# A change to a kernel

A Trainium2 kernel in raw Bass for eight cores. Each change is traced through the code before it is run; then its result is given, and at the end why.

## The inputs

From the reference program:

~~~python
kernel_name = 'mk_conv_preact_d4_conv_nchw128_921e75'
~~~

The reference program's inputs, by name, type and shape, before any split over the cores:

~~~text
x: float32 [4, 128, 128, 128]
L0_conv_ln_w: float32 [128]
L0_conv_ln_b: float32 [128]
L0_conv_W_in: float32 [512, 128]
L0_conv_conv_w: float32 [256, 4]
L0_conv_conv_b: float32 [256]
L0_conv_W_xproj: float32 [40, 256]
L0_conv_W_dt: float32 [256, 8]
L0_conv_b_dt: float32 [256]
L0_conv_A_log: float32 [256, 16]
L0_conv_D: float32 [256]
L0_conv_W_out: float32 [128, 256]
L1_conv_w_kg: float32 [36, 32, 3, 3]
L1_conv_b_kg: float32 [36]
L1_conv_w_pw: float32 [128, 32, 1, 1]
L1_conv_b_pw: float32 [128]
L2_conv_weight: float32 [8, 128, 128, 3, 3]
L2_conv_bias_e: float32 [8, 128]
L2_conv_fc_w: float32 [8, 128]
L2_conv_fc_b: float32 [8]
L2_conv_se_w1: float32 [16, 128]
L2_conv_se_w2: float32 [128, 16]
L3_conv_weight: float32 [128, 128, 3, 3]
L3_conv_conv_bias: float32 [128]
L3_conv_bias: float32 [1]
~~~

## The kernel

This version passes the check below. Parts that the changes do not touch are left out, as marked.

~~~python
from contextlib import ExitStack
import numpy as np
import concourse.bass as bass
from concourse import mybir
from concourse.bass import ds
F32 = mybir.dt.float32
F32R = mybir.dt.float32r
ALU = mybir.AluOpType
ACT = mybir.ActivationFunctionType
CORES = 8
BATCH, C, H, W = 4, 128, 128, 128
ROWS = 4
T = ROWS * W
TILES = H // ROWS
SPLIT = CORES // BATCH
OWN = TILES // SPLIT
HALVES = 2
DS = 16
D_CONV = 4
QUADS = 4
STATES = 4
GROUPS = DS // STATES
UNITS = HALVES * GROUPS
NUNITS = UNITS * TILES
X_BUFS, DA_BANKS, ZS_BUFS, U_BUFS = 5, 3, 3, 2
# ... lines 26 to 33 stand in the diff
KERNELS = 4 * TAPS
MODES = 16
RING, SPECTRUM_RING = 2, 4
BC_BANKS = 4
WINS1, W2_AT, W3_AT, CONV_AT = 3, 6, 6, 5
DFT_LAG, KEEP_LAG, NORM_LEAD = 2, 3, 2
WINDOW_AT = OWN + 4, OWN + 5
BY_COLUMNS_AT, LOW_AT, JOIN_AT, REST_AT = (4, 5, 6), 0, (1, 3), 6
PADW = W + 2
LN_EXP = "natural_log_exp_and_others"
SILU = "silu_and_others"
# ... lines 45 to 51 stand in the diff
def steps():
    return range(FIRST, LAST + 1)
def tile_at(w, stage):
    t, left = divmod(w - AT[stage], UNITS)
    return t if left == 0 and 0 <= t < TILES else None
# ... lines 57 to 66 stand in the diff
    return POOLED[n]
def vectored(n):
    return VECTORED[n]
def c_spread(g, n):
    return sum(on_pool(UNITS * t + g) or on_pool(UNITS * t + GROUPS + g) for t in range(n))
def held(q):
    return q % UNITS == UNITS - 1
def due(q):
    return q + 2 if on_pool(q) or held(q) else q + 1
def shape_tables():
    f = np.float64
    eye = np.eye(C, dtype=f)
    mean = np.full((C, C), 1.0 / C)
    group = np.kron(np.eye(C // 4), np.full((4, 4), 0.25))
    state_sel = np.zeros((C, DS))
    for n in range(DS):
        state_sel[C_ROW + STATES * (n % STATES) + n // STATES, n] = 1.0
    sum_sel = np.kron(np.eye(C // QUADS), np.ones((STATES, 1)))
    kernel_sel = np.zeros((C, KERNELS))
    for m in range(KERNELS):
        kernel_sel[m, m] = kernel_sel[64 + m, m] = 1.0
    shift_sel = np.zeros((C, 3, C))
    for kx in range(3):
        for m in range(KERNELS):
            shift_sel[KERNELS * kx + m, kx, m] = shift_sel[KERNELS * kx + m, kx, 64 + m] = 1.0
    two_pi = 2 * np.pi / W
    w, fr, hh = np.arange(W), np.arange(MODES), np.arange(H)
    fw = np.zeros((W, MODES, 2))
    fw[:, :, 0], fw[:, :, 1] = np.cos(two_pi * np.outer(w, fr)), -np.sin(two_pi * np.outer(w, fr))
    cos_h, sin_h = np.cos(two_pi * np.outer(hh, fr)), np.sin(two_pi * np.outer(hh, fr))
    fh = np.stack([np.stack([cos_h, -sin_h], 1), np.stack([sin_h, cos_h], 1)], 1)
    rot = np.zeros((2, 2, MODES, 2, MODES))
    for axis, phase in ((0, fr[None, :] + 0 * fr[:, None]), (1, fr[:, None] + 0 * fr[None, :])):
        for r in range(2):
            rot[axis, 0, :, r, :] = np.cos(two_pi * phase)
            rot[axis, 1, :, r, :] = (1, -1)[r] * np.sin(two_pi * phase)
    ta = np.zeros((4, 2, MODES, TILES, ROWS, 4, 2))
    for fy in range(4):
        c, s = (np.transpose(v.reshape(TILES, ROWS, MODES), (2, 0, 1)) for v in (cos_h, sin_h))
        ta[fy, 0, :, :, :, fy, 0], ta[fy, 1, :, :, :, fy, 0] = c, -s
        ta[fy, 0, :, :, :, fy, 1], ta[fy, 1, :, :, :, fy, 1] = s, c
    tb = np.zeros((4, ROWS, 4, 2, ROWS, W))
# ... lines 109 to 117 left out
        "t_shift_sel": shift_sel,
        "t_fw": fw.reshape(W, 32), "t_fh": fh.reshape(H, 64), "t_rot": rot.reshape(1, -1),
        "t_ta": ta.reshape(C, TILES * 32), "t_tb": np.stack([tb[:, :, 0], -tb[:, :, 1]], 1).reshape(C, T),
    }
def build(nc, io, out):
    ctx = ExitStack()
    with ctx:
        def sb(name, shape, dt=F32):
            return ctx.enter_context(nc.sbuf_tensor(name, shape, dt))
        def sem(name):
            return ctx.enter_context(nc.semaphore(name))
        xres = sb("xres", [C, (H + 2) * W])
        square = sb("square", [C, 4 * C])
        ident, center, meanmat, groupmat = (square[:, C * k:C * (k + 1)] for k in range(4))
        c_sel = sb("c_sel", [C, GROUPS, C])
        sum_sel = sb("sum_sel", [C, C // QUADS])
        hl = [sb(f"hl{p}", [C, T], F32R) for p in range(2)]
        w_c = sb("w_c", [C, D_CONV, HALVES * C])
        w_z = sb("w_z", [C, HALVES * C])
        w_x = sb("w_x", [C, HALVES, C])
        w_dt = sb("w_dt", [C, HALVES, C])
        w_out = sb("w_out", [C, HALVES, C])
        w_skip = sb("w_skip", [C, HALVES, C])
        a_neg = sb("a_neg", [C, UNITS * QUADS])
        state = sb("state", [C, UNITS * QUADS])
        cols = sb("cols", [C, 64])
        (ln_w, ln_b, eps_gn, b_kg, b_pw, b_e, b_l3, b_one) = (cols[:, k:k + 1] for k in range(8))
        x_bias, z_bias, conv_b, row_on, d_skip = (cols[:, 8 + 2 * k:10 + 2 * k] for k in range(5))
        dt_one, cen_bias = row_on[:, 0:1], row_on[:, 1:2]
        gmean, grstd, dmean, gvar, se, avg, se_mid, se_exp, glog, spare, gshift = (
            cols[:, 18 + k:19 + k] for k in range(11))
        mv = cols[:, 30:32]
        neg_mean, neg_dmean, totals = cols[:, 56:57], cols[:, 57:58], cols[:, 58:60]
        conv_w = cols[:, 32:40].rearrange("p (h k) -> p h k", h=HALVES)
        w_sum, u_bias = (cols[:, lo:lo + 8].rearrange("p (k h) -> p k h", h=HALVES) for lo in (40, 48))
        ones = sb("ones", [C, 1])
        stats = sb("stats", [C, TILES, 6])
        tile_sums = sb("tile_sums", [C, 2, TILES])
        def carve(tensor):
            at = [0]
            def take(n):
                at[0] += n
# ... lines 160 to 166 stand in the diff
        def quads(n):
            return take(QUADS * n).rearrange("p (d t) -> p d t", d=QUADS)
        chain = [quads(T) for _ in range(X_BUFS)]
        delta_rep, du_rep = ([quads(T) for _ in range(HALVES)] for _ in range(2))
        b_sb = [take(T) for _ in range(GROUPS)]
        c_sb = {g: take(T) for g in (1, 2)}
        u, zs = [halves() for _ in range(U_BUFS)], [halves() for _ in range(ZS_BUFS)]
        delta, tmp = halves(), halves()
        du = tmp
# ... lines 176 to 182 stand in the diff
        arena = sb("arena", [C, 24324 + ROWS * PAIRS - RING * TAPS * T])
        take = carve(arena)
        take_early = carve(w_c.rearrange("p k c -> p (k c)"))
        kernel_sel = take_early(KERNELS)
        w_kg, shift_sel = (take_early(3 * C).rearrange("p (k m) -> p k m", k=3) for _ in range(2))
        w_pw = take_early(C)
        w2 = take(TAPS * C).rearrange("p (k o) -> p k o", k=TAPS)
        w3 = take(TAPS * C).rearrange("p (k o) -> p k o", k=TAPS)
        se_w1, se_w2 = take(C), take(C)
        tab_a = take(OWN * 32)
        tab_b = take(T)
        fw, fh, rot = take(2 * MODES), take(4 * MODES), take(4 * T)
        win = [take(6 * PADW).rearrange("p (r w) -> p r w", r=6) for _ in range(2)]
        out_buf = [take(T) for _ in range(2)]
        over = take(2 * T)
        gated = [over[:, T * k:T * (k + 1)] for k in range(2)]
        win.append(over[:, 0:6 * PADW].rearrange("p (r w) -> p r w", r=6))
        dft_flat = take(TILES * C)
        w_half = [dft_flat[:, 0:TAPS * C].rearrange("p (k o) -> p k o", k=TAPS), w2]
        w_mid = [v.rearrange("p (k o) -> p k o", k=6) for v in (
            dft_flat[:, TAPS * C:(TAPS + 6) * C], w_c.rearrange("p k c -> p (k c)")[:, 0:6 * C])]
        w_parts = []
        for w, mid in zip((w2, w3), w_mid):
            outer = w.rearrange("p (y x) o -> p x y o", x=3)
            w_parts.append([outer[:, 0], outer[:, 2], mid[:, 0:3, :], mid[:, 3:6, :]])
        dft_wt = dft_flat.rearrange("p (f c) -> p f c", f=2 * MODES)
        rot_tmp = gated[0]
        lower_half = take(1)
        mid2 = take(ROWS * PAIRS).rearrange("p (r j) -> p r j", r=ROWS)
        o_t = take(T).rearrange("p (j k) -> p j k", j=4)
        ta = [take(32) for _ in range(2)]
        low = [take(C) for _ in range(2)]
        w_hl = [sb(f"w_hl{k}", [C, 3 * len(PRODUCTS), C], F32R) for k in range(2)]
        tap_sel = w_hl[0][:, 0:TAPS, :]
        SIZE = len(PRODUCTS) * WIN_ROWS * PAIRS
        def transformed(flat):
            return flat.rearrange("p (c r j) -> p c r j", c=len(PRODUCTS), r=WIN_ROWS)
        v_parts = [sb(f"v_part{k}", [C, SIZE], F32R)[:, :] for k in range(2)]
        by_column = [v[:, 0:ROWS * PADW].rearrange("p (r w) -> p r w", r=ROWS) for v in v_parts]
        shift_rounded = v_parts[0][:, ROWS * PADW:ROWS * PADW + 3 * C].rearrange("p (k m) -> p k m", k=3)
        with nc.sbuf_tensor("over", [C, RING * TAPS * T], F32) as over:
            prods = [over[:, TAPS * T * p:TAPS * T * (p + 1)].rearrange("p (k t) -> p k t", k=TAPS) for p in range(2)]
# ... lines 225 to 232 left out
        bank = [ctx.enter_context(nc.psum_tensor(f"bank{k}", [C, T], F32)) for k in range(8)]
        work0, work1 = bank[0], bank[1]
        da_ps, c_ps, mid_ps, y_ps = bank[0:DA_BANKS], bank[3], bank[4:6], bank[6:8]
# ... lines 236 to 238 left out
        names = """weights_in kernels_in late_in prep_pool prep_dve prep_pe prep_act
# ... lines 240 to 242 left out
            sp_ready delta_ready du_ready skip_done cbc_ready drive_ready da_ready ct_ps ct_ready ht_ready tprod_ready
# ... lines 244 to 251 left out
        S = {n: sem(n) for n in names}
        x_first = [sem(f"x_first{k}") for k in range(8)]
        delta_in, du_in = ([sem(f"{n}_in{h}") for h in range(HALVES)] for n in ("delta", "du"))
        b_in, c_in = [sem(f"b_in{g}") for g in range(GROUPS)], {g: sem(f"c_in{g}") for g in c_sb}
        stored = [sem(f"stored{p}") for p in range(2)]
        def px(i, rows=ROWS, up=0):
            return xres[:, ds(W * (1 - up) + T * i, rows * W)]
# ... lines 259 to 279 left out
        rep_done, spread_done = 16 * QUADS, 16 * STATES
        block = ctx.enter_context(nc.Block())
        @block.sync
        def _(sp):
# ... lines 284 to 290 left out
            def replicate(t, h, src, dst, signal):
                for d in range(QUADS):
                    part = src[32 * d:32 * (d + 1), h, :].unsqueeze(1).broadcast_to([32, STATES, T])
                    sp.dma_start(dst[h][:, d, :], part).then_inc(signal[h], 16)
            def spread(dst, t, row, signal):
                for s in range(STATES):
                    part = dts[t % 2][row + STATES * s:row + STATES * s + 1, :].unsqueeze(1).broadcast_to([1, 32, T])
                    sp.dma_start(dst[s::STATES, :], part).then_inc(signal, 16)
            for w in steps():
                for g in range(GROUPS):
                    t = tile_at(w, f"b{g}")
                    if t is not None:
                        sp.wait_ge(S["dts_ready"], t + 1)
                        if t:
                            sp.wait_ge(S["drive_ready"], UNITS * (t - 1) + GROUPS + g + 1)
                        spread(b_sb[g], t, B_ROW + g, b_in[g])
                for g in c_sb:
                    t = tile_at(w, f"c{g}")
                    if t is not None and c_spread(g, t + 1) > c_spread(g, t):
                        sp.wait_ge(S["dts_ready"], t + 1)
                        if t:
                            sp.wait_ge(S["pprod_ready"], pooled(UNITS * (t - 1) + GROUPS + g + 1))
                        spread(c_sb[g], t, C_ROW + g, c_in[g])
                for h in range(HALVES):
                    t = tile_at(w, f"rep{h}")
                    if t is not None:
                        sp.wait_ge(S["delta_ready"], t + 1)
                        if t:
                            sp.wait_ge(S["da_ready"], QUADS * (UNITS * (t - 1) + GROUPS * (h + 1)))
                        replicate(t, h, delta, delta_rep, delta_in)
                        sp.wait_ge(S["du_ready"], t + 1)
                        if t:
                            sp.wait_ge(S["drive_ready"], UNITS * (t - 1) + GROUPS * (h + 1))
                        replicate(t, h, du, du_rep, du_in)
            sp.wait_ge(S["xc_ready"], HALVES * TILES)
            for dst, src in kernels:
                sp.dma_start(dst, src).then_inc(S["kernels_in"], 16)
            sp.wait_ge(S["x0_upd"], TILES)
            for dst, src in late:
                sp.dma_start(dst, src).then_inc(S["late_in"], 16)
            for i in range(TILES):
                sp.wait_ge(S["dftw_ready"], i + 1)
                sp.dma_start(dft_wt[ROWS * i:ROWS * (i + 1), :, :], dft_w[:, i, :]).then_inc(S["dftt_ready"], 16)
            def store(i, p, seen, left):
                sp.wait_ge(S["out_ready"], i + 1)
                sp.dma_start(out[:, T * i:T * (i + 1)], out_buf[p]).then_inc(stored[p], 16)
            tiles(store, OWN)
            for p in range(2):
                sp.wait_ge(stored[p], 16 * (OWN // 2))
        @block.tensor
        def _(pe):
            def mm(dst, lhs, rhs, start=True, stop=True):
                return pe.matmul(dst, lhs, rhs, start=start, stop=stop)
            pe.wait_ge(S["weights_in"], loaded)
            for k in range(4):
                last_mm = mm(bank[2][:, k:k + 1], w_in_raw[:, C * k:C * (k + 1)], ln_b)
            last_mm.then_inc(S["prep_pe"], 1)
            def group_norm(layer):
                s = layer + 1
                pe.wait_ge(S["mv_ready"], s)
                mm(work0[:, 0:1], groupmat, mv[:, 0:1]).then_inc(S["gmean_ps"], 1)
                pe.wait_ge(S["gvar_ready"], s)
                mm(work1[:, 0:1], groupmat, gvar).then_inc(S["gvar_ps"], 1)
            group_norm(0)
            pe.wait_ge(S["center_ready"], 1)
            mm(work1[:, 1:2], center, gmean).then_inc(S["cenb_ps"], 1)
            pe.wait_ge(S["prep_dve"], D_CONV + 2)
            pe.wait_ge(S["prep_pool"], 3)
            def bcast_c(q):
                t, k = divmod(q, UNITS)
# ... lines 361 to 368 stand in the diff
                if t:
                    pe.wait_ge(S["gate_done"], HALVES * (t - 1) + h + 1)
                mm(y_ps[h][:, :], w_skip[:, h, :], u[t % U_BUFS][:, h, :], stop=False).then_inc(S["skip_done"], 1)
            def sums(q):
                h, n = divmod(q % UNITS, GROUPS)
                if on_pool(q):
                    pe.wait_ge(S["pprod_ready"], pooled(q + 1))
                else:
                    pe.wait_ge(S["prod_ready"], vectored(q + 1))
                for d in range(QUADS):
                    m = mm(y_ps[h][32 * d:32 * (d + 1), :], sum_sel[:, :], chain[q % X_BUFS][:, d, :],
                           start=False, stop=(n == GROUPS - 1))
                m.then_inc(S["sums_done"], 1)
            def turn_rates(t):
                pe.wait_ge(S["dts_ready"], t + 1)
# ... lines 384 to 409 stand in the diff
                pe.wait_ge(S["xn_ready"], t + 1)
                if t and h == 1:
                    pe.wait_ge(S["ct_ready"], t)
                for k in range(D_CONV):
                    m = mm(mid_ps[h][:, :], w_c[:, k, C * h:C * (h + 1)], xn[:, k:k + T],
                           start=(k == 0), stop=(k == D_CONV - 1))
                m.then_inc(S["xc_ready"], 1)
            for w in steps():
                t = tile_at(w, "silu")
                if t is not None:
                    for n, h in enumerate((1, 0)):
                        pe.wait_ge(S["u_ready"], HALVES * t + n + 1)
                        mm(mid_ps[h][:, :], w_z[:, C * h:C * (h + 1)], xn[:, D_CONV - 1:]).then_inc(S["z_ready"], 1)
                t = tile_at(w, "turn")
                if t is not None:
                    turn_rates(t)
# ... lines 426 to 435 stand in the diff
                    turned_sums(q, 3)
                for q in (w - 2, w - 1):
                    if unit(q) is not None and not on_act(q) and due(q) == w:
                        sums(q)
                for h in range(HALVES):
                    t = tile_at(w, f"skip{h}")
                    if t is not None:
                        skip(t, h)
# ... lines 444 to 450 stand in the diff
                        turned_sums(q, b)
                t = tile_at(w, "project")
                if t is not None:
                    pe.wait_ge(S["gate_done"], HALVES * (t + 1))
                    pe.wait_ge(S["delta_ready"], min(t + 3, TILES))
                    pe.wait_ge(S["ct_ready"], min(t + 2, TILES))
                    mm(mid_ps[1][:, :], ident, px(t), stop=False)
                    for h in range(HALVES):
                        m = mm(mid_ps[1][:, :], w_out[:, h, :], zs[t % ZS_BUFS][:, h, :], start=False, stop=(h == 1))
                    m.then_inc(S["proj_ready"], 1)
                t = tile_at(w, "norm_in")
                if t is not None:
                    if t:
                        pe.wait_ge(S["delta_ready"], t)
                    mm(mid_ps[0][:, :], center, px(t)).then_inc(S["cen_ready"], 1)
                t = tile_at(w, "variance")
                if t is not None:
                    pe.wait_ge(S["sq_ready"], t + 1)
                    if t >= 3:
                        pe.wait_ge(S["x0_upd"], t - 2)
                    mm(mid_ps[1][:, :], meanmat, sq).then_inc(S["var_ready"], 1)
                for h in range(HALVES):
                    t = tile_at(w, f"xc{h}")
                    if t is not None:
                        convolved(t, h)
                t = tile_at(w, "xdbl")
                if t is not None:
                    pe.wait_ge(S["zs_ready"], HALVES * t + 1)
                    for h in range(HALVES):
                        m = mm(mid_ps[1][:, :], w_x[:, h, :], u[t % U_BUFS][:, h, :], start=(h == 0), stop=(h == 1))
                    m.then_inc(S["xdbl_ready"], 1)
                t = tile_at(w, "dt")
                if t is not None:
                    pe.wait_ge(S["zs_ready"], HALVES * (t + 1))
                    pe.wait_ge(S["dts_ready"], t + 1)
# ... lines 486 to 492 stand in the diff
            def by_columns(t, ky):
                if ky == 0:
                    pe.wait_ge(S["win1"], t + 1)
                m = mm(bank[2][:, :].rearrange("p (r w) -> p r w", r=ROWS), w_kg[:, ky, :],
                       win[t % WINS1][:, ky:ky + ROWS, 1:W + 1], start=(ky == 0), stop=(ky == 2))
                if ky == 2:
                    m.then_inc(S["bycol_ps"], 1)
            def join_columns(t, part):
                pe.wait_ge(S["byhigh_ready" if part == 0 else "bylow_ready"], t + 1)
                for kx in range(3):
                    m = mm(bank[3][:, :].rearrange("p (r w) -> p r w", r=ROWS), shift_rounded[:, kx, :],
                           by_column[part][:, :, kx:kx + W], start=(part == 0 and kx == 0), stop=(part == 1 and kx == 2))
                if part == 1:
                    m.then_inc(S["kern_ready"], 1)
            def pointwise(t, p):
                pe.wait_ge(S["x1_upd"], t + 1)
                mm(bank[p][:, :], w_pw[:, :], prods[p][:, TAPS - 1, :], stop=False)
                pe.wait_ge(S["sump_ready"], t + 1)
                mm(bank[p][:, :], w_pw[:, :], prods[p][:, 0, :], start=False).then_inc(S["pw_ready"], 1)
            def pointwise_tap(t, p, k):
                if k == 0:
                    pe.wait_ge(S["x1_upd"], t + 1)
                pe.wait_ge(S["prod1_ready"], TAPS * t + k + 1 + BC_BANKS)
                m = mm(bank[p][:, :], w_pw[:, :], prods[p][:, k, :], start=(k == 0), stop=(k == TAPS - 1))
                if k == TAPS - 1:
                    m.then_inc(S["pw_ready"], 1)
            for ky in range(3):
                by_columns(0, ky)
            pe.wait_ge(S["selectors"], 1)
            for part in range(2):
                join_columns(0, part)
            for ky in range(3):
                by_columns(1, ky)
            def tile1(t, p, seen, left):
                for k in range(TAPS):
                    if k == 0:
                        pe.wait_ge(S["kl_ready"], t + 1)
                    pe.wait_ge(S["prod1_ready"], TAPS * t + k + 1)
                    mm(bank[4 + (TAPS * t + k) % BC_BANKS][:, :], tap_sel[:, k, :], hl[p][:, :]).then_inc(S["bc_ready"], 1)
                    if not left and k >= BC_BANKS:
                        pointwise_tap(t, p, k - BC_BANKS)
                    if left and k in JOIN_AT:
                        join_columns(t + 1, JOIN_AT.index(k))
                    if left == 2 and k in BY_COLUMNS_AT:
                        by_columns(t + 2, BY_COLUMNS_AT.index(k))
# ... lines 538 to 545 left out
            mm(work0[:, 0:1], se_w1, avg).then_inc(S["se1_ps"], 1)
            pe.wait_ge(S["se1_ready"], 1)
            mm(work1[:, 0:1], se_w2, se_mid).then_inc(S["se2_ps"], 1)
            def conv(t, p, layer, stop=True):
# ... lines 550 to 552 left out
                for c in range(len(PRODUCTS)):
                    dst = conv_ps[layer][p][c // 2][:, ROWS * PAIRS * (c % 2):ROWS * PAIRS * (c % 2 + 1)]
                    for ky in range(3):
                        for w_part, x_part in ((0, 0), (0, 1), (1, 0)):
                            m = mm(dst.rearrange("p (r j) -> p r j", r=ROWS), w_hl[w_part][:, 3 * c + ky, :],
# ... lines 558 to 566 left out
            def turn_rows(t):
# ... lines 568 to 574 left out
                for r in range(ROWS):
                    m = pe.transpose(bank[k][:, W * r:W * (r + 1)], g_norm[k][:, W * r:W * (r + 1)], ident)
                m.then_inc(S["rowt_ps"], 1)
            def dft_rows(t):
# ... lines 579 to 582 left out
                for r in range(ROWS):
                    m = mm(bank[4 + k][32 * r:32 * (r + 1), 0:C], fw, row_t[k][:, W * r:W * (r + 1)])
# ... lines 585 to 591 left out
            for fy in range(MODES):
                mm(work0[:, 32 * fy:32 * (fy + 1)], dft_wt[:, 2 * fy, :], fh[:, 0:32], stop=False)
                m = mm(work0[:, 32 * fy:32 * (fy + 1)], dft_wt[:, 2 * fy + 1, :], fh[:, 32:64], start=False)
# ... lines 595 to 598 left out
            for k in range(TAPS):
# ... lines 600 to 602 left out
                for j in range(4):
                    m = mm(o_ps[j][:, 0:C], x_tap[:, k, C * j:C * (j + 1)], w3[:, k, :],
                           start=(k == 0), stop=(k == TAPS - 1))
            m.then_inc(S["o_ps"], 1)
            def low_rows(t, p):
                pe.wait_ge(S["ta_ready"], t + 1)
                for j in range(4):
                    m = mm(low_ps[p][32 * j:32 * (j + 1), 0:C], ta[p], o_t[:, j, :])
                m.then_inc(S["low_ps"], 1)
            pe.wait_ge(S["o_ready"], 1)
            low_rows(0, 0)
            def tile3(t, p, seen, left):
                if seen == 2:
                    conv(t, p, 3, False)
                if left:
                    low_rows(t + 1, 1 - p)
                pe.wait_ge(S["low_ready"], t + 1)
                mm(conv_ps[3][p][0][:, :], low[p], tab_b, start=False).then_inc(S["conv3_ready"], 1)
            tiles(tile3, OWN)
        @block.scalar
        def _(act):
            act.wait_ge(S["prep_pool"], 1)
            for dst, src in loads:
                act.dma_start(dst, src).then_inc(S["weights_in"], 16)
            act.preload_act_table_set(LN_EXP)
            act.wait_ge(S["weights_in"], loaded)
            act.activation(a_neg[:, :], a_neg[:, :], ACT.Exp).then_inc(S["prep_act"], 1)
            def group_norm(layer):
                s = layer + 1
                act.wait_ge(S["gvar_ps"], s)
                act.activation(glog, work1[:, 0:1], ACT.Ln, bias=eps_gn).then_inc(S["glog_ready"], 1)
                act.wait_ge(S["glog_ready"], s)
                act.activation(grstd, glog, ACT.Exp, scale=-0.5).then_inc(S["grstd_ready"], 1)
            group_norm(0)
            act.wait_ge(S["prep_dve"], D_CONV + 2)
            act.wait_ge(S["prep_pool"], 3)
            def save(q):
                k = q % UNITS
                act.wait_ge(S["scan_ready"], QUADS * (q + 1))
                act.activation(state[:, QUADS * k:QUADS * (k + 1)].unsqueeze(2),
                               chain[q % X_BUFS][:, :, T - 1:T], ACT.Copy).then_inc(S["st_saved"], 1)
            def decay(i):
                q, d = divmod(i, QUADS)
                t, k = divmod(q, UNITS)
                h = k // GROUPS
                act.wait_ge(delta_in[h], rep_done * (t + 1))
                if i >= DA_BANKS:
                    act.wait_ge(S["scan_ready"], i - DA_BANKS + 1)
# ... lines 651 to 663 stand in the diff
                if t >= U_BUFS:
                    act.wait_ge(S["skip_done"], HALVES * (t - U_BUFS + 1))
                    act.wait_ge(S["du_ready"], t - U_BUFS + 1)
                for n, h in enumerate((1, 0)):
                    act.wait_ge(S["xc_ready"], HALVES * t + n + 1)
                    first = D_CONV - 1 if t == 0 else 0
                    for c in range(first):
                        act.activation(u[t % U_BUFS][:, h, c:c + 1], mid_ps[h][:, c:c + 1], ACT.Silu,
                                       bias=u_bias[:, c, h:h + 1])
                    act.activation(u[t % U_BUFS][:, h, first:T], mid_ps[h][:, first:T], ACT.Silu,
                                   bias=u_bias[:, D_CONV - 1, h:h + 1]).then_inc(S["u_ready"], 1)
                if t >= ZS_BUFS:
                    act.wait_ge(S["proj_ready"], t - ZS_BUFS + 1)
                for n, h in enumerate((1, 0)):
                    act.wait_ge(S["z_ready"], HALVES * t + n + 1)
                    act.activation(zs[t % ZS_BUFS][:, h, :], mid_ps[h][:, :], ACT.Silu,
                                   bias=z_bias[:, h:h + 1]).then_inc(S["zs_ready"], 1)
                act.preload_act_table_set(LN_EXP)
            def after_decay(w, n):
                t = tile_at(w, "norm_in")
                if t is not None and n == 0 and t:
                    act.wait_ge(S["xn_ready"], t)
                    act.wait_ge(S["z_ready"], HALVES * t)
                    act.activation(xn[:, 0:D_CONV - 1], xn[:, T:T + D_CONV - 1], ACT.Copy).then_inc(S["hist_done"], 1)
                if t is not None and n == 3:
                    act.wait_ge(S["cenb_ready"], 1)
                    act.wait_ge(S["cen_ready"], t + 1)
                    act.activation(sq, mid_ps[0][:, :], ACT.Square, bias=cen_bias).then_inc(S["sq_ready"], 1)
                t = tile_at(w, "variance")
                if t is not None and n == 1:
                    act.wait_ge(S["var_ready"], t + 1)
                    act.activation(rs, mid_ps[1][:, :], ACT.Ln, bias=eps_gn).then_inc(S["lnv_ready"], 1)
                if t is not None and n == 2:
                    act.wait_ge(S["lnv_ready"], t + 1)
                    act.activation(rs, rs, ACT.Exp, scale=-0.5).then_inc(S["rs_ready"], 1)
                t = tile_at(w, "xdbl")
                if t is not None and n == 1:
                    act.wait_ge(S["xdbl_ready"], t + 1)
                    if t >= 2:
                        act.wait_ge(S["cbc_ready"], vectored(UNITS * (t - 1)))
                        for signal in b_in:
                            act.wait_ge(signal, spread_done * (t - 1))
                        for g in c_sb:
                            if c_spread(g, t - 1):
                                act.wait_ge(c_in[g], spread_done * c_spread(g, t - 1))
                    act.activation(dts[t % 2], mid_ps[1][:, :], ACT.Identity, bias=dt_one).then_inc(S["dts_ready"], 1)
# ... lines 710 to 721 stand in the diff
                t = tile_at(w, "stats")
                if t is not None and n == 2:
                    keep_squares(t)
                t = tile_at(w, "dt")
                if t is not None and n < HALVES:
                    if t:
                        act.wait_ge(du_in[n], rep_done * t)
                    act.wait_ge(S["dt_ready"], HALVES * t + n + 1)
                    act.activation(tmp[:, n, :], mid_ps[n][:, :], ACT.Exp).then_inc(S["exp_done"], 1)
                if t is not None and n == 2:
                    act.wait_ge(S["exp_done"], HALVES * (t + 1))
                    act.activation(tmp, tmp, ACT.Ln, bias=1.0).then_inc(S["sp_ready"], 1)
            def keep_sum(t):
                act.wait_ge(S["proj_ready"], t + 1)
                act.activation(px(t), mid_ps[1][:, :], ACT.Copy,
                               accum_out=tile_sums[:, 0, t:t + 1]).then_inc(S["x0_upd"], 1)
            def keep_squares(t):
                act.wait_ge(S["x0_upd"], t + 1)
                act.wait_ge(S["neg_ready"], 1)
                act.wait_ge(S["xn_ready"], min(t + 4, TILES))
                act.activation(sq, px(t), ACT.Square, bias=neg_mean,
                               accum_out=tile_sums[:, 1, t:t + 1]).then_inc(S["stats_done"], 1)
            for w in steps():
                q = unit(w)
                if q is not None:
                    save(q)
                t = tile_at(w, "silu")
                if t is not None:
                    gates(t)
                for n in range(QUADS):
                    i = QUADS * (w + 1) + DA_BANKS + n
                    if 0 <= i < QUADS * NUNITS:
                        decay(i)
                    after_decay(w, n)
            group_norm(1)
            def high_columns(t):
                act.wait_ge(S["bycol_ps"], t + 1)
                act.activation(by_column[0][:, :, 1:W + 1], bank[2][:, :].rearrange("p (r w) -> p r w", r=ROWS),
                               ACT.Copy).then_inc(S["byhigh_ready"], 1)
            def high_kernels(t, p):
                act.wait_ge(S["kern_ready"], t + 1)
                act.activation(hl[p][:, :], bank[3][:, :], ACT.Identity, bias=b_kg).then_inc(S["kh_ready"], 1)
            def fill_window(dst, t):
                first, last = int(t == 0), WIN_ROWS - int(t == TILES - 1)
                for r in range(WIN_ROWS):
                    if not first <= r < last:
                        act.activation(dst[:, r, 1:W + 1], ident, ACT.Copy, scale=0.0)
                return act.activation(dst[:, first:last, 1:W + 1],
                                      px(t, WIN_ROWS, 1).rearrange("p (r w) -> p r w", w=W)[:, first:last, :],
                                      ACT.Identity, scale=grstd, bias=gshift)
# ... lines 772 to 782 left out
            def tile1(t, p, seen, left):
                if t + WINS1 - 1 < TILES:
                    window1(t + WINS1 - 1)
                if t == W2_AT:
                    act.wait_ge(S["late_in"], LATE)
                    act.activation(w_half[0], w2, ACT.Copy, scale=0.5).then_inc(S["w_halved"], 1)
# ... lines 789 to 793 left out
            def round_weights(parts):
                for c, w in enumerate(parts):
                    a = act.activation(w_hl[0][:, 3 * c:3 * (c + 1), :], w, ACT.Copy)
# ... lines 797 to 811 left out
            act.activation(se_exp, work1[:, 0:1], ACT.Exp, scale=-1.0).then_inc(S["seexp_ready"], 1)
            def high_products(t, p, layer):
# ... lines 814 to 816 left out
                act.activation(v_hl[p][0], v_win[p], ACT.Copy).then_inc(S[f"v_high{layer}"], 1)
            def copy_m2(t, layer):
# ... lines 819 to 821 left out
                act.activation(mid2, conv_ps[layer][t % 2][1][:, ROWS * PAIRS:].rearrange("p (r j) -> p r j", r=ROWS),
                               ACT.Copy).then_inc(S[f"mid_ready{layer}"], 1)
            window2(1, 1)
            def tile2(t, p, seen, left):
# ... lines 826 to 830 left out
                if t == W3_AT:
                    act.wait_ge(S["w_split"], 1)
                    act.activation(w_half[1], w3, ACT.Copy, scale=0.5).then_inc(S["w_halved"], 1)
# ... lines 834 to 839 left out
            def normalise_tile(t):
# ... lines 841 to 844 left out
                act.activation(g_norm[k], px(t), ACT.Identity, scale=grstd, bias=gshift).then_inc(S["g3_lower"], 1)
            def copy_turned(t):
# ... lines 847 to 850 left out
                act.activation(row_t[k], bank[k][:, :], ACT.Copy).then_inc(S["rowt_ready"], 1)
# ... lines 852 to 858 left out
            for j in range(4):
                a = act.activation(o_t[:, j, :], o_ps[j][:, 0:C], ACT.Copy)
            a.then_inc(S["o_ready"], 1)
            def tile3(t, p, seen, left):
# ... lines 863 to 865 left out
                act.activation(low[p], low_ps[p][:, 0:C], ACT.Copy).then_inc(S["low_ready"], 1)
# ... lines 867 to 871 left out
        def _(pool):
# ... lines 873 to 876 left out
            for k in range(GROUPS):
                pool.tensor_copy(c_sel[:, k, :].rearrange("p (r j) -> p r j", j=STATES),
                                 state_sel_raw[:, STATES * k:STATES * (k + 1)].unsqueeze(1).broadcast_to([C, 32, STATES]))
            for h in range(HALVES):
                pool.tensor_scalar(w_skip[:, h, :], ident, d_skip[:, h:h + 1], None, ALU.mult)
# ... lines 882 to 886 left out
            for w in steps():
# ... lines 888 to 892 left out
                if q is not None:
                    t, k = divmod(q, UNITS)
                    h, g = divmod(k, GROUPS)
                    pool.wait_ge(b_in[g], spread_done * (t + 1))
                    pool.wait_ge(du_in[h], rep_done * (t + 1))
                    if q >= X_BUFS:
                        pool.wait_ge(S["sums_done"], q - X_BUFS + 1)
                    pool.tensor_tensor(chain[q % X_BUFS], du_rep[h],
# ... lines 901 to 903 left out
                if q is not None and on_pool(q):
                    t, k = divmod(q, UNITS)
                    g = k % GROUPS
                    pool.wait_ge(c_in[g], spread_done * c_spread(g, t + 1))
                    pool.wait_ge(S["st_saved"], q + 1)
                    x = chain[q % X_BUFS]
# ... lines 910 to 955 left out
        def _(dve):
# ... lines 957 to 1027 left out
            def pad_rows():
                for r in (0, H + 1):
                    dve.tensor_scalar(xres[:, W * r:W * (r + 1)], ident, 0.0, gmean, ALU.mult,
# ... lines 1031 to 1038 left out
            def scan(q, d):
                k = q % UNITS
                i = QUADS * q + d
                dve.wait_ge(S["da_ready"], i + 1)
                if d == 0:
                    dve.wait_ge(S["drive_ready"], q + 1)
                    if q >= UNITS:
                        dve.wait_ge(S["st_saved"], q - UNITS + 1)
                x = chain[q % X_BUFS][:, d, :]
# ... lines 1048 to 1050 left out
            def read_out(q):
                dve.wait_ge(S["cbc_ready"], vectored(q + 1))
                dve.wait_ge(S["st_saved"], q + 1)
                x = chain[q % X_BUFS]
                dve.tensor_tensor(x, x, c_ps[:, :].unsqueeze(1).broadcast_to([C, QUADS, T]),
                                  ALU.mult).then_inc(S["prod_ready"], 1)
            def after_scan(w, d):
                t = tile_at(w, "xn")
                if t is not None and d == 1:
# ... lines 1060 to 1065 left out
                    dve.scalar_tensor_tensor(out=xn[:, D_CONV - 1:], in0=mid_ps[0][:, :], scalar=cen_bias, in1=rs,
                                             op0=ALU.add, op1=ALU.mult).then_inc(S["xn_ready"], 1)
                t = tile_at(w, "delta")
                if t is not None and d == 1:
                    dve.wait_ge(S["sp_ready"], t + 1)
                    for h in range(HALVES):
                        if t:
                            dve.wait_ge(delta_in[h], rep_done * t)
                        a = dve.scalar_tensor_tensor(out=delta[:, h, :], in0=tmp[:, h, :], scalar=LINEAR_FROM,
                                                     in1=mid_ps[h][:, :], op0=ALU.min, op1=ALU.max)
                    a.then_inc(S["delta_ready"], 1)
                q = unit(w - 1)
                if q is not None and held(q) and not on_pool(q) and d == 0:
                    read_out(q)
                q = unit(w)
                if q is not None and not on_pool(q) and not on_act(q) and not held(q) and d == (2 if q % UNITS == 0 else 3):
                    read_out(q)
            for w in steps():
# ... lines 1084 to 1088 left out
                for h in range(HALVES):
                    t = tile_at(w, f"gate{h}")
                    if t is not None:
                        dve.wait_ge(S["sums_done"], UNITS * t + GROUPS * (h + 1))
# ... lines 1093 to 1173 left out
            def outputs(t, p, layer, bias):
                product = [b[:, lo:lo + ROWS * PAIRS] for b in conv_ps[layer][p] for lo in (0, ROWS * PAIRS)]
                m0, m3, m1, _ = (v.rearrange("p (r j) -> p r j", r=ROWS) for v in product)
# ... lines 1177 to 1224 left out
            for t in range(TILES + KEEP_LAG):
# ... lines 1226 to 1235 left out
                if t in WINDOW_AT:
                    dve.wait_ge(S["own_rows"], t - OWN + 1)
                    window(WINDOW_AT.index(t), WINDOW_AT.index(t), "win3")
# ... lines 1239 to 1275 left out
def kernel(**inputs):
# ... lines 1277 to 1285 left out
    a_log = x["L0_conv_A_log"].reshape(HALVES, QUADS, 32, GROUPS, STATES).transpose(2, 4, 0, 3, 1).reshape(C, -1)
    dt_cols, bc_cols = x["L0_conv_W_xproj"].T[:, 0:8], x["L0_conv_W_xproj"].T[:, 8:40]
    b_cols, c_cols = (v.reshape(HALVES * C, GROUPS, STATES).transpose(0, 2, 1).reshape(HALVES * C, DS)
                      for v in (bc_cols[:, 0:DS], bc_cols[:, DS:]))
# ... lines 1290 to 1293 left out
    for g in range(4):
        rows = slice(32 * g, 32 * (g + 1))
        for kx in range(3):
            at_kx = KERNELS * kx + TAPS * g
            w_kg[rows, :, at_kx:at_kx + TAPS] = kg[g, kx]
        w_pw[rows, rows] = x["L1_conv_w_pw"].reshape(4, 32, 32)[g].T
# ... lines 1300 to 1323 left out
    for core in range(CORES):
        image, half = divmod(core, SPLIT)
# ... lines 1326 to 1336 left out
    for core in range(CORES):
        image, half = divmod(core, SPLIT)
        y[image, :, half] = done.results[core]["out"]
    return y.reshape(BATCH, C, H, W)
~~~

## The check

Each version is built for the chip and then run in the instruction-level simulator with its race detector on. The run must end, and the outputs must be finite and agree with the reference within bounds. A version can fail by a data race, a semaphore race, a deadlock, NaN or inf, wrong values, a read of memory that it has not written, or a refusal by the build. The simulator fills memory that was never written with NaN and refuses most reads of bytes that still belong to an earlier tile.

## Change 1, to the kernel above

~~~diff
--- before.py
+++ after.py
@@ -26,8 +26,8 @@
 B_ROW, C_ROW, ONE_ROW = 32, 48, 96
 LINEAR_FROM = 20.0
 TAPS = 9
-TURNED, BLOCKS = 3, T // C
-TURN_AT = {(0, 0): 0, (0, 1): 1, (0, 3): 2, (1, 1): 3}
+TURNED, BLOCKS = (6, 3), T // C
+TURN_AT = {3: {(0, 0): 0, (0, 1): 1, (0, 3): 2, (1, 1): 3}, 6: {(0, 1): 0, (0, 3): 1, (1, 0): 2, (1, 1): 3}}
 PRODUCTS = (0, 3, 1, 2)
 PAIRS = W // 2
 WIN_ROWS = ROWS + 2
@@ -45,7 +45,7 @@
 AT = {
     "norm_in": -12, "variance": -11, "xn": -10, "xc1": -10, "xc0": -9, "silu": -8,
     "xdbl": -7, "dt": -6, "delta": -5, "du": -4, "rep0": -4, "rep1": -2,
-    "b0": -4, "b1": -3, "b2": -2, "b3": -2, "c1": -1, "c2": 0,
+    "b0": -4, "b1": -3, "b2": -2, "b3": -2, "c1": 3, "c2": 0,
     "turn": -2, "skip0": -1, "skip1": 3, "gate0": 6, "gate1": 10, "project": 12, "stats": 15,
 }
 FIRST, LAST = min(AT.values()), NUNITS - UNITS + max(AT.values())
@@ -57,10 +57,11 @@
 def unit(q):
     return q if 0 <= q < NUNITS else None
 def on_pool(q):
-    t, k = divmod(q, UNITS)
-    return k in (2, 6) or (k == 1 and t % 2 == 1)
+    return q % UNITS in (2, 5)
 def on_act(q):
-    return q % UNITS == TURNED
+    return q % UNITS in TURNED
+def turned(q):
+    return sum(on_act(j) for j in range(q))
 POOLED = [sum(on_pool(j) for j in range(n)) for n in range(NUNITS + 1)]
 VECTORED = [sum(not on_pool(j) and not on_act(j) for j in range(n)) for n in range(NUNITS + 1)]
 def pooled(n):
@@ -160,7 +161,7 @@
                 assert at[0] <= tensor.shape[1], (at, tensor.shape)
                 return tensor[:, at[0] - n:at[0]]
             return take
-        with nc.sbuf_tensor("arena0", [C, 31280], F32) as arena0:
+        with nc.sbuf_tensor("arena0", [C, 31328], F32) as arena0:
             take = carve(arena0)
         def halves(n=T):
             return take(HALVES * n).rearrange("p (h t) -> p h t", h=HALVES)
@@ -176,7 +177,8 @@
         xn = take(T + D_CONV)[:, 0:T + D_CONV - 1]
         dts = [take(T) for _ in range(2)]
         sq = rs = take(T)
-        c_turned = take(BLOCKS * STATES).rearrange("p (b s) -> p b s", b=BLOCKS)
+        c_turned = [take(BLOCKS * len(TURNED) * STATES).rearrange("p (b m s) -> p b m s", b=BLOCKS, s=STATES)
+                    for _ in range(2)]
         w_in_raw = arena0[:, 0:4 * C]
         conv_rows = arena0[:, 4 * C:4 * C + D_CONV * HALVES * C].rearrange("p (k c) -> p k c", k=D_CONV)
         state_sel_raw = arena0[:, 12 * C:12 * C + DS]
@@ -361,8 +363,8 @@
                 pe.wait_ge(S["dts_ready"], t + 1)
                 if vectored(q):
                     pe.wait_ge(S["prod_ready"], vectored(q))
-                if k == TURNED + 1:
-                    pe.wait_ge(S["tprod_ready"], BLOCKS * (t + 1))
+                if turned(q):
+                    pe.wait_ge(S["tprod_ready"], BLOCKS * turned(q))
                 mm(c_ps[:, :], c_sel[:, k % GROUPS, :], dts[t % 2]).then_inc(S["cbc_ready"], 1)
             def skip(t, h):
                 pe.wait_ge(S["u_ready"], HALVES * (t + 1))
@@ -384,26 +386,26 @@
                 pe.wait_ge(S["lnv_ready"], min(t + 2, TILES))
                 if t >= 2:
                     pe.wait_ge(S["x0_upd"], t - 1)
+                rows = ident[:, C_ROW:C_ROW + DS].rearrange("p (s g) -> p g s", s=STATES)[:, 2:4, :]
                 for b in range(BLOCKS):
-                    m = mm(mid_ps[1][:, STATES * b:STATES * (b + 1)], dts[t % 2][:, C * b:C * (b + 1)],
-                           ident[:, C_ROW + TURNED:C_ROW + DS:STATES])
+                    m = mm(mid_ps[1][:, 2 * STATES * b:2 * STATES * (b + 1)].rearrange("p (m s) -> p m s", s=STATES),
+                           dts[t % 2][:, C * b:C * (b + 1)], rows)
                 m.then_inc(S["ct_ps"], 1)
             def turn_block(q, b):
-                t = q // UNITS
                 if b == 0:
                     pe.wait_ge(S["scan_ready"], QUADS * (q + 1))
                     pe.wait_ge(S["prod_ready"], vectored(q))
                 else:
-                    pe.wait_ge(S["tprod_ready"], BLOCKS * t + b)
+                    pe.wait_ge(S["tprod_ready"], BLOCKS * turned(q) + b)
                 for d in range(QUADS):
                     m = pe.transpose(c_ps[:, C * d:C * (d + 1)], chain[q % X_BUFS][:, d, C * b:C * (b + 1)], ident)
                 m.then_inc(S["ht_ready"], 1)
             def turned_sums(q, b):
-                t, h = q // UNITS, q % UNITS // GROUPS
-                pe.wait_ge(S["tprod_ready"], BLOCKS * t + b + 1)
+                h = q % UNITS // GROUPS
+                pe.wait_ge(S["tprod_ready"], BLOCKS * turned(q) + b + 1)
                 for s in range(STATES):
                     m = mm(y_ps[h][:, C * b:C * (b + 1)], chain[q % X_BUFS][:, s, C * b:C * (b + 1)], ident,
-                           start=False, stop=(b == BLOCKS - 1 and s == STATES - 1))
+                           start=False, stop=(q % UNITS == GROUPS - 1 and b == BLOCKS - 1 and s == STATES - 1))
                 if b == BLOCKS - 1:
                     m.then_inc(S["sums_done"], 1)
             def convolved(t, h):
@@ -426,10 +428,12 @@
                 q = unit(w)
                 if q is not None and on_act(q):
                     turn_block(q, 0)
-                if q is not None and not on_pool(q) and not on_act(q) and q % UNITS != TURNED + 1:
+                if q is not None and not on_pool(q) and not on_act(q) and q % UNITS not in (4, 7):
                     bcast_c(q)
                 q = unit(w - 1)
                 if q is not None and on_act(q):
+                    if q % UNITS == 6:
+                        turn_block(q, 2)
                     turn_block(q, 3)
                 q = unit(w - 2)
                 if q is not None and on_act(q):
@@ -444,7 +448,8 @@
                 q = unit(w)
                 if q is not None and on_act(q):
                     turn_block(q, 1)
-                    turn_block(q, 2)
+                    if q % UNITS == 3:
+                        turn_block(q, 2)
                 q = unit(w - 1)
                 if q is not None and on_act(q):
                     for b in range(BLOCKS - 1):
@@ -486,7 +491,7 @@
                     for h in range(HALVES):
                         mm(mid_ps[h][:, :], w_dt[:, h, :], dts[t % 2]).then_inc(S["dt_ready"], 1)
                 q = unit(w)
-                if q is not None and q % UNITS == TURNED + 1:
+                if q is not None and q % UNITS in (4, 7):
                     bcast_c(q)
             pe.wait_ge(S["kernels_in"], KERNELS_IN)
             group_norm(1)
@@ -651,13 +656,13 @@
                 act.activation(da_ps[i % DA_BANKS][:, :], delta_rep[h][:, d, :], ACT.Exp,
                                scale=a_neg[:, QUADS * k + d:QUADS * k + d + 1]).then_inc(S["da_ready"], 1)
             def turned_product(q, b):
-                t = q // UNITS
-                act.wait_ge(S["ht_ready"], BLOCKS * t + b + 1)
+                t, m = q // UNITS, TURNED.index(q % UNITS)
+                act.wait_ge(S["ht_ready"], BLOCKS * turned(q) + b + 1)
                 act.wait_ge(S["ct_ready"], t + 1)
-                turned = c_ps[:, :].rearrange("p (m s) -> p s m", s=STATES)
+                h_t = c_ps[:, :].rearrange("p (m s) -> p s m", s=STATES)
                 for s in range(STATES):
-                    a = act.activation(chain[q % X_BUFS][:, s, C * b:C * (b + 1)], turned[:, s, :], ACT.Copy,
-                                       scale=c_turned[:, b, s:s + 1])
+                    a = act.activation(chain[q % X_BUFS][:, s, C * b:C * (b + 1)], h_t[:, s, :], ACT.Copy,
+                                       scale=c_turned[t % 2][:, b, m, s:s + 1])
                 a.then_inc(S["tprod_ready"], 1)
             def gates(t):
                 act.preload_act_table_set(SILU)
@@ -710,12 +715,13 @@
                 t = tile_at(w, "turn")
                 if t is not None and n == 0:
                     act.wait_ge(S["ct_ps"], t + 1)
-                    act.activation(c_turned, mid_ps[1][:, 0:BLOCKS * STATES].rearrange("p (b s) -> p b s", b=BLOCKS),
+                    act.activation(c_turned[t % 2], mid_ps[1][:, 0:2 * BLOCKS * STATES].rearrange("p (b m s) -> p b m s", b=BLOCKS, s=STATES),
                                    ACT.Copy).then_inc(S["ct_ready"], 1)
                 for later in range(2):
                     q = unit(w - later)
-                    if q is not None and on_act(q) and (later, n) in TURN_AT:
-                        turned_product(q, TURN_AT[later, n])
+                    at = TURN_AT[q % UNITS] if q is not None and on_act(q) else {}
+                    if (later, n) in at:
+                        turned_product(q, at[later, n])
                 t = tile_at(w, "project")
                 if t is not None and n == 2:
                     keep_sum(t)
~~~

### Trace

1. Inventory of the diff.
- `TURNED` becomes the tuple (6, 3). `TURN_AT` becomes a table per unit.
- `c1` moves from -1 to 3 in `AT`.
- `on_pool` is k in (2, 5), `on_act` is k in (6, 3), and `turned(q)` counts ACT units below q.
- `arena0` grows from 31280 to 31328 words.
- `c_turned` becomes two buffers of [4 b, 2 m, 4 s].
- `bcast_c` waits for `BLOCKS * turned(q)` on `tprod_ready`.
- `turn_rates` writes 32 columns of bank 5 from a three-dimensional slice of `ident`.
- `turn_block` and `turned_sums` use `turned(q)`. The stop flag is limited to unit 3.
- The PE loop issues block 2 of unit 6 one step later, and sends units 4 and 7 to the late `bcast_c`.
- ACT's `turned_product` and its rate copy take the new shapes and slots.

2. Space. Old `c_turned` was 4·4 = 16 words. New is 2·(4·2·4) = 64. The growth of 48 equals 31328 − 31280, so the assert in `carve` keeps its margin. Bytes per partition in printed tensors: arena0 125312, xres 66560, square 2048, c_sel 2048, sum_sel 128, hl 4096, w_c 4096, five weights of 1024 = 5120, a_neg 128, state 128, cols 256, ones at most 32, stats 768, tile_sums 256. The sum is 210976. The Trainium skill's SBUF page leaves about 208 KiB, so about 1,850 bytes remain. `arena0` is released at once, and the later set (arena 15364, w_hl 3072, v_parts 3072, over 9216 words = 30724) is smaller. It fits.

3. Does each turned unit get its own C rows? `state_sel` places n = 4g + s at row `C_ROW + 4s + g`. The slice `"p (s g) -> p g s"` then `[:, 2:4, :]` gives m = 0 for g = 2 and m = 1 for g = 3. `TURNED.index(6)` is 0, and unit 6 has g = 2. `TURNED.index(3)` is 1 with g = 3. The unsorted tuple is right. The output is 8 columns per block, 32 in all, and the operand is a free-dimension stride pattern in SBUF with dim 0 untouched, so it is legal.

4. Lifetime of `c_turned`. Tile t is copied at w = 8t−2, n = 0. At that step unit 8(t−1)+6 = 8t−2 begins its products, still needing tile t−1's rates at steps 8t−2 and 8t−1. They lie in the other parity. The buffer being overwritten held tile t−2, whose last read was ACT's own at step 8t−9, and ACT is strict FIFO. The new data are guarded by `ct_ready >= t + 1`.

5. Bank 5 around the rates. `turn_rates(t)` waits `dts_ready`, `lnv_ready >= t+2` and `x0_upd >= t−1`. The next writer, `convolved(t+1, 1)` at the same step, waits `ct_ready >= t+1`, which ACT gives at n = 0. Widening the write to 32 columns stays inside that guard.

6. Bank 3 (`c_ps`) for one tile, t = 0. Users in PE order: bcast 0, bcast 1, blocks of 3, bcast 4, blocks of 6, bcast 7.
- `turn_block(3,0)` waits `prod_ready >= vectored(3)` = 2, units 0 and 1.
- Blocks 1 to 3 wait `tprod_ready` 1, 2, 3.
- `bcast_c(4)` waits 4·turned(4) = 4.
- `turn_block(6,0)` waits prod 3, including unit 4. Its later blocks wait 4·1 + b = 5, 6, 7.
- `bcast_c(7)` waits 4·turned(7) = 8.
- `bcast_c(8)` waits prod 4, covering unit 7.
For t = 31, the last wait is 4·64 = 256. Every change of owner carries a completed-reader count, so no bank conflict appears.

7. Could ACT and DVE wait on each other? `decay(i)` at ACT step w, slot n has i = 4(w+1)+3+n and waits `scan_ready >= i − 2`, which is scan (w+1, n). DVE's scan loop is left out. `read_out(w)` at d = 2 or 3 needs `save(w)`, hence all four scans of w, so the passing kernel must scan w+1 at step w. At w = 7, n = 1, `decay(36)` needs scan (8,1), which DVE issues in its step 7. Block 3 of unit 6 follows. `bcast_c(7)` at PE's step-7 end waits for it, and `read_out(7)` runs at DVE step 8. A suspected ring through `read_out(7)` therefore has no closing edge.

8. PE against ACT for unit 6. PE step 6 issues block 0, then block 1 after ACT's slot (0,1). ACT takes block 1 at (0,3). PE step 7 opens with block 2, ACT takes it at (1,0), then PE issues block 3 and ACT takes it at (1,1). Between PE blocks 1 and 2 stands `convolved(t,1)`, waiting for `xn_ready` from DVE step 6, d = 1, which needs da 29 from ACT step 5. Nothing there needs block 2. `gates` at step 8 gets `z_ready` at the head of PE step 8.

9. Order of `sums_done`. Unit 4 at step 5, after unit 3's last block in the same step; unit 5 (pool) due at 7; unit 6's block 3 at step 8; unit 7 at 9, then unit 8 at 9. Counts rise in unit order, so Pool's reuse wait `q − X_BUFS + 1` and DVE's gates at 8t+4 and 8t+8 mean what they say. For example drive 11 waits 7, met at PE step 8, before scan 11 at step 10.

10. Accumulation in `y_ps`. Half 0 ends with unit 3, half 1 with unit 7, whose `sums` carries stop since n = 3. Unit 6 now has no stop, as more sums follow. `skip1` at 8t+3 starts half 1 before unit 4's sums at 8t+5, after gate1 at 8t+2.

11. Spreads for Pool. g = 1 serves unit 5 only and g = 2 unit 2 only, so `c_spread(g, n)` = n for both. `c1` of tile t waits `pooled(8(t−1)+6)` = 2t, covering unit 5 of tile t−1. `c2` waits also 2t. ACT's rewrite of `dts` at w = 8t−7 waits `c_in[1]` for tile t−2, issued at SP step 8t−13. SP step 8t+3 precedes Pool's need at unit 5. Pool's loop offsets are left out, and the printed waits give no reverse edge.

12. Writes into `chain`. `turned_product(q,b)` overwrites columns of block b after `ht_ready` for the transposes of all four quads. `save(q)` reads column T−1 earlier on ACT, at step q, while block 3 is written at q+1. Unit 6 keeps that order.

13. Names. `h_t` replaces the local `turned`, so the global function is not shadowed in the printed lines. `at` in `after_decay` is local. Any use of `TURNED` in omitted lines cannot be judged.

14. Weighing. No fault was met. The riskiest access is unit 6's read of the rates while tile t's are written, closed by `c_turned[t % 2]`. Next is bank 3's handover, closed by `BLOCKS * turned(q)`. The forecast is a pass, with residual doubt on the unseen Pool and DVE loop heads.

Verdict before the run: it passes the check (chance of passing: 87 in 100).

### Result

The version passed the check. It also gave the right result on a Trainium2 chip.

## Why change 1 passed

A near version failed with a data race:

~~~text
RaceCondition: Single-core race (core 0)
READ(arena0) without proper synchronization with prior op WRITE(arena0) which is Activation instruction #113, but this READ is only synchronized with Activation instructions through #108.
Prior Instruction I-11439 : ACT Activation wait:S[ct_ps]>=2 out=[dt.float32@arena0_set+30724:[[31296, 128], [1, 32]]] in=[dt.float32@bank5_set:[[512, 128], [1, 32]], 0, 1, 0] func=ActivationFunctionType.Copy  update:S[ct_ready]++1
[cut]
~~~

From that version to this one:

~~~diff
--- before.py
+++ after.py
@@ -162,5 +162,5 @@
                 return tensor[:, at[0] - n:at[0]]
             return take
-        with nc.sbuf_tensor("arena0", [C, 31296], F32) as arena0:
+        with nc.sbuf_tensor("arena0", [C, 31328], F32) as arena0:
             take = carve(arena0)
         def halves(n=T):
@@ -178,5 +178,6 @@
         dts = [take(T) for _ in range(2)]
         sq = rs = take(T)
-        c_turned = take(BLOCKS * len(TURNED) * STATES).rearrange("p (b m s) -> p b m s", b=BLOCKS, s=STATES)
+        c_turned = [take(BLOCKS * len(TURNED) * STATES).rearrange("p (b m s) -> p b m s", b=BLOCKS, s=STATES)
+                    for _ in range(2)]
         w_in_raw = arena0[:, 0:4 * C]
         conv_rows = arena0[:, 4 * C:4 * C + D_CONV * HALVES * C].rearrange("p (k c) -> p k c", k=D_CONV)
@@ -662,5 +663,5 @@
                 for s in range(STATES):
                     a = act.activation(chain[q % X_BUFS][:, s, C * b:C * (b + 1)], h_t[:, s, :], ACT.Copy,
-                                       scale=c_turned[:, b, m, s:s + 1])
+                                       scale=c_turned[t % 2][:, b, m, s:s + 1])
                 a.then_inc(S["tprod_ready"], 1)
             def gates(t):
@@ -715,5 +716,5 @@
                 if t is not None and n == 0:
                     act.wait_ge(S["ct_ps"], t + 1)
-                    act.activation(c_turned, mid_ps[1][:, 0:2 * BLOCKS * STATES].rearrange("p (b m s) -> p b m s", b=BLOCKS, s=STATES),
+                    act.activation(c_turned[t % 2], mid_ps[1][:, 0:2 * BLOCKS * STATES].rearrange("p (b m s) -> p b m s", b=BLOCKS, s=STATES),
                                    ACT.Copy).then_inc(S["ct_ready"], 1)
                 for later in range(2):
~~~

The easiest place to break is the rate buffer. With unit 6 turned, ACT copies tile 1's C rates at step 6, n = 0, and unit 6 of tile 0 multiplies by tile 0's rates from n = 1 of that step into step 7.

In the near version both used one `c_turned`. Its message names the write as the copy with `wait:S[ct_ps]>=2`. The read is cut off. It is likely unit 6's `scale=` operand, whose `act.wait_ge(S["ct_ready"], t + 1)` asks only for 1 while the copy raises the count to 2. Waiting for 2 would still have given tile 1's rates to tile 0.

Here `c_turned[t % 2]` puts tile 1's copy in the other slot, and `ct_ready >= 1` covers the slot that is read. Slot reuse is safe too. Tile t − 2's last read is at step 8t − 9 and the rewrite at 8t − 2. In between, PE's `bcast_c` has waited `BLOCKS * turned(q)` on `tprod_ready` before `turn_rates` raises `ct_ps`.

The rule is the message's, and the vector engine page agrees: on ScalarE or VectorE the same engine's queue order does not make a read after a write safe, so a wait or an explicit drain must cover it. The old kernel turned only unit 3, whose products end at step 8t + 4, before the next copy at 8t + 6.

The trace in hindsight. The forecast was right, and step 4 decided it: it found tile t − 1's rates still in use at steps 8t − 2 and 8t − 1, and the other parity keeping them. Step 4 rests the slot's reuse on "ACT is strict FIFO". The firmer closure is the `tprod_ready` waits on PE ahead of `ct_ps`, which step 6 lists for another purpose. Steps 7 and 8 rest on the left-out DVE scan loop, step 11 on Pool's left-out loop offsets, and step 13 on omitted lines that might use `TURNED`. The simulator pass settles the doubts about a deadlock and a leftover use of the name there. The correct chip run is separate evidence.

To carry over. When a second consumer later in a tile is added to a buffer refilled once per tile, compare its last read with the next refill, and check that the count it waits for covers the last write to that same slot, even when one engine does both.
